# A change to a kernel

A Trainium2 kernel in raw Bass. Each change is traced through the code before it is run; then its result is given, and at the end why.

## The inputs

From the reference program:

~~~python
kernel_name = 'mk_gnn_preln_d4_gnn_r8_56a604'
~~~

The reference program's inputs, by name, type and shape:

~~~text
x: float32 [384, 512]
src: int32 [12672]
dst: int32 [12672]
edge_attr_128: float32 [12672, 128]
edge_type_2: int32 [12672]
L0_gnn_Wq: float32 [512, 512]
L0_gnn_Wk: float32 [512, 512]
L0_gnn_Wv: float32 [512, 512]
L0_gnn_bq: float32 [512]
L0_gnn_bk: float32 [512]
L0_gnn_bv: float32 [512]
L1_gnn_basis1: float32 [30, 512, 512]
L1_gnn_att1: float32 [2, 30]
L1_gnn_gate_w1: float32 [2, 512, 1]
L1_gnn_root1: float32 [512, 512]
L1_gnn_bias1: float32 [512]
L1_gnn_basis2: float32 [30, 512, 512]
L1_gnn_att2: float32 [2, 30]
L1_gnn_gate_w2: float32 [2, 512, 1]
L1_gnn_root2: float32 [512, 512]
L1_gnn_bias2: float32 [512]
L2_gnn_W1: float32 [512, 1024]
L2_gnn_att_src1: float32 [8, 128]
L2_gnn_att_dst1: float32 [8, 128]
L2_gnn_b1: float32 [1024]
L2_gnn_W2: float32 [1024, 512]
L2_gnn_att_src2: float32 [8, 64]
L2_gnn_att_dst2: float32 [8, 64]
L2_gnn_b2: float32 [512]
L3_gnn_W1: float32 [512, 640]
L3_gnn_b1: float32 [512]
L3_gnn_W2: float32 [512, 512]
L3_gnn_b2: float32 [512]
L3_gnn_W_ih: float32 [1536, 512]
L3_gnn_W_hh: float32 [1536, 512]
L3_gnn_b_ih: float32 [1536]
L3_gnn_b_hh: float32 [1536]
L3_gnn_gamma: float32 [512]
L3_gnn_beta: float32 [512]
L3_gnn_run_mean: float32 [512]
L3_gnn_run_var: float32 [512]
~~~

## The kernel

This version passes the check below. Parts that the changes do not touch are left out, as marked.

~~~python
from contextlib import ExitStack
import concourse.bass as bass
import concourse.mybir as mybir
from concourse.alu_op_type import AluOpType as ALU
ACT = mybir.ActivationFunctionType
AX_X = mybir.AxisListType.X
F32 = mybir.dt.float32
F32R = mybir.dt.float32r
BF16 = mybir.dt.bfloat16
F16 = mybir.dt.float16
I32 = mybir.dt.int32
P = 128
N = 384
NT = N // P
F = 512
FC = F // P
E = 12672
ET = E // P
ED = 128
HEADS = 8
D0 = F // HEADS
BASES = 30
REL = 2
# ... lines 24 to 28 left out
ROWS = 4
KP = BASES * ROWS
# ... lines 31 to 33 left out
PB = HALF // ROWS // PM
TB = PB // 4
# ... lines 36 to 49 stand in the diff
            return ctx.enter_context(nc.sbuf_tensor(name, shape, dt))
        def sem(name):
            return ctx.enter_context(nc.semaphore(name))
# ... lines 53 to 55 left out
        ring_p = mixm[:, DS * SLOT:(DS + PS) * SLOT].rearrange("p (k n) -> p k n", k=PS)
        w_mix = [mixm[:, o:o + 4096] for o in (14336, 22528)]
        def w_rows(l, r, c):
# ... lines 59 to 74 stand in the diff
        att = h[:, :, 0:N]
        rows = sb("rows", [P, 3, F])
# ... lines 77 to 79 left out
        ident = sb("ident", [P, P])
        ones = sb("ones", [P, P])
        dst_f = sb("dst_f", [P, ET])
        dstw_f = sb("dstw_f", [P, ET])
# ... lines 84 to 87 left out
        spread = sb("spread", [P, 2, 192])
        gw = sb("gw", [P, 2, FC, REL])
        bqk = sb("bqk", [D0, 2])
# ... lines 91 to 98 left out
        hsum = sb("hsum", [P, FC])
        smax = sb("smax", [P, NT])
        ssum = sb("ssum", [P, NT])
# ... lines 102 to 144 left out
        tmp = node[:, 4608:9216].rearrange("p (q n) -> p q n", q=LB)
        idx = sb("idx", [P, LB // LC, LC], I32)
        pool_mark = sb("pool_mark", [P, 1])
        bn = sb("bn", [P, 5, FC])
        bn_ve = sb("bn_ve", [P, FC])
# ... lines 150 to 175 stand in the diff
        out_sem = sem("out_sem")
        consts = sem("consts")
# ... lines 178 to 180 left out
        sums_ok = sem("sums_ok")
# ... lines 182 to 187 left out
        h_ok = sem("h_ok")
# ... lines 189 to 192 left out
        l0_mm = sem("l0_mm")
        qk_ok = sem("qk_ok")
# ... lines 195 to 203 stand in the diff
        sc_mm = sem("sc_mm")
        sc_ok = sem("sc_ok")
        ex_ok = sem("ex_ok")
# ... lines 207 to 212 left out
        yT_mm = sem("yT_mm")
        yT_ok = sem("yT_ok")
        rg_mm = sem("rg_mm")
# ... lines 216 to 219 left out
        sp_ok = sem("sp_ok")
        x2_ok = sem("x2_ok")
# ... lines 222 to 285 left out
        bank = [ps[:, b, :] for b in range(8)]
        def bank3(b, w):
# ... lines 288 to 298 stand in the diff
        GB = [1, 2, 3, 1, 2, 3, 1, 2, 3]
# ... lines 300 to 322 stand in the diff
            sp.wait_ge(set_ok, 1)
# ... lines 324 to 331 stand in the diff
            sp.dma_start(ga_wT[0], a["ga_w1T"]).then_inc(ld_gaT[0], 16)
            for b in range(24, 2 * PB):
                load_p(b)
# ... lines 335 to 337 left out
            sp.dma_start(ga_b, a["ga_b"].partition_broadcast(P)).then_inc(ld_gab, 16)
            sp.dma_start(b1, a["b1"].partition_broadcast(P)).then_inc(ld_l3, 16)
            sp.wait_ge(mix_done, 4 * BASES)
            sp.dma_start(ga_wT[1], a["ga_w2T"]).then_inc(ld_gaT[1], 16)
            sp.dma_start(ga_w[1], a["ga_w2"]).then_inc(ld_ga[1], 16)
            sp.wait_ge(rg_mm, 2 * NT)
            sp.dma_start(w1a, a["w1a"]).then_inc(ld_l3, 16)
            sp.wait_ge(x2_ok, NT)
            sp.dma_start(b_hh, a["b_hh"].partition_broadcast(P)).then_inc(ld_l3, 16)
# ... lines 347 to 351 left out
            sp.dma_start(b_ih, a["b_ih"].partition_broadcast(P)).then_inc(ld_b3, 16)
            sp.wait_ge(ls_sum, 1)
            def edges(i, first):
                for m in range(LB // LC):
                    if not first:
                        sp.wait_ge(sum_ok, i * LB + (LC * m - LB + LC))
                    at = bass.ds(i * (LB // LC) + m, 1)
                    sp.dma_start(ea[:, m:m + 1, :], a["edge_attr"][:, at, :]).then_inc(ld_ea[m], 16)
                    sp.dma_start(idx[:, m:m + 1, :], a["src_idx"][:, at, :]).then_inc(ld_ea[m], 16)
# ... lines 361 to 363 left out
            with sp.Fori(1, ET // LB) as i:
                edges(i, False)
            for t in range(NT):
                sp.wait_ge(out_ok, t + 1)
                sp.dma_start(out[:, t, :], x[:, t, :]).then_inc(out_sem, 16)
# ... lines 369 to 379 stand in the diff
                           allow_small_or_imprecise_dtypes=True).then_inc(consts, 1)
            def load_d(k):
# ... lines 382 to 388 stand in the diff
                pool.wait_ge(exg_ok, n + 1)
                hd = n % HEADS
                nc.gpsimd.tensor_tensor(ex[:, hd % 3], ex[:, hd % 3], cnt, ALU.mult).then_inc(pg_ok, 1)
# ... lines 392 to 415 left out
        def _(act):
            def ln_act(s, before=None):
                act.wait_ge(ln_var, s + 1)
                nc.scalar.activation(lnv[:], ve[:], ACT.Ln).then_inc(s_step, 1)
                act.wait_ge(s_step, (s if before is None else before) + 1)
                nc.scalar.activation(y0[:], lnv[:], ACT.Exp, scale=-0.5).then_inc(ln_y, 1)
                act.wait_ge(ln_scale, s + 1)
                for t in range(NT):
                    nc.scalar.activation(h[:, t, :], x[:, t, :], ACT.Relu, bias=nbias[:, t:t + 1],
                                         scale=rstd[:, t:t + 1]).then_inc(h_ok, 1)
            def hT_act(s):
                for c in (1, 3):
                    act.wait_ge(hT_mm, FC * s + c + 1)
                    nc.scalar.copy(hT[:, c, :], bank[c][:, 0:N]).then_inc(hT_s, 1)
            def rows_out(n):
                act.wait_ge(p_used, TB * (n + 1))
                l, q = divmod(n, HALF // 64)
                for r in range(REL):
                    to = w_rows(l, r, q // 2)[64 * (q % 2):64 * (q % 2) + 64, :]
                    nc.scalar.copy(to, bank[6 + n % 2][64 * r:64 * r + 64, :]).then_inc(w_cp, 1)
            def relational_act(l):
                act.wait_ge(gate_mm, l + 1)
                nc.scalar.activation(gate[:], bank3(4, REL), ACT.Sigmoid).then_inc(gate_ok, 1)
                for g in range(REL * FC):
                    act.wait_ge(yT_mm, REL * FC * l + g + 1)
# ... lines 441 to 458 stand in the diff
            rows_out(3)
# ... lines 460 to 469 stand in the diff
                act.wait_ge(wa_mm, g + 1)
                kc = FC * (g + 1)
                v = bank[4 + g][:, 0:kc * 16].rearrange("p (c e n) -> p c e n", c=kc, e=2)
                for e in range(2):
                    ins = nc.scalar.copy(wa[g][:, :, 32 * e:32 * e + 8], v[:, :, e, :])
                ins.then_inc(wa_ok, 1)
            def attention_act(g):
                nh = C[g]
                act.wait_ge(aT_mm, g + 1)
                nc.scalar.copy(aT, bank[4][0:40, 0:N]).then_inc(aT_ok, 1)
                nc.scalar.copy(aT_hi[:], bank[4][0:HEADS, 0:N]).then_inc(aT_ok, 1)
                banks, per = hx_banks(g)
# ... lines 482 to 510 left out
            for t in range(NT):
                ins = nc.scalar.activation(tmp[:, t, :], o_ga[1][:, t, :], ACT.Exp, bias=lmax[:, t:t + 1],
                                           accum_out=lsum[:, t:t + 1])
# ... lines 514 to 519 left out
            nc.scalar.activation(bn_y0[:], bn_y0[:], ACT.Exp, scale=-0.5).then_inc(bn_y, 1)
            ln_act(3, 5)
            hT_act(4)
            def window_out(i):
# ... lines 524 to 526 left out
                nc.scalar.copy(zs, bank[7][0:WIN, :]).then_inc(z_ok, 1)
# ... lines 528 to 553 left out
        def _(dve):
            steps = [0]
            def link(ins):
                steps[0] += 1
                ins.then_inc(v_step, 1)
                dve.wait_ge(v_step, steps[0])
            def ln_vec(s, fill=()):
                for t in range(NT):
                    ins = nc.vector.bn_stats(stats[:, t, :], x[:, t, :])
                link(ins)
                for t in range(NT):
                    ins = nc.vector.bn_aggr(mv[:, t, :], stats[:, t, :])
                link(ins)
                nc.vector.tensor_scalar(ve[:], mv[:, :, 1], LN_EPS, None, ALU.add).then_inc(ln_var, 1)
                for u in fill:
                    mix(u)
                dve.wait_ge(ln_y, s + 1)
                link(nc.vector.tensor_tensor(y1[:], y0[:], y0[:], ALU.mult))
                link(nc.vector.tensor_tensor(y1[:], y1[:], ve[:], ALU.mult))
                link(nc.vector.tensor_scalar(y1[:], y1[:], -0.5, 1.5, ALU.mult, ALU.add))
                link(nc.vector.tensor_tensor(rstd[:], y0[:], y1[:], ALU.mult))
                nc.vector.scalar_tensor_tensor(out=nbias[:], in0=mv[:, :, 0], scalar=-1.0, in1=rstd[:],
                                               op0=ALU.mult, op1=ALU.mult).then_inc(ln_scale, 1)
            def hT_vec(s):
                for c in (0, 2):
                    dve.wait_ge(hT_mm, FC * s + c + 1)
                    nc.vector.tensor_copy(hT[:, c, :], bank[c][:, 0:N]).then_inc(hT_v, 1)
            flat = mixc[:].rearrange("p l b r -> p (l b) r")
            def mix(u):
                layer, b = divmod(u, BASES)
                k = u // 2
                dve.wait_ge(ld_d[k % DS], 16 * (k // DS + 1))
                basis = ring_d[:, k % DS, (u % 2) * REL * F:(u % 2 + 1) * REL * F]
                for r in range(REL):
                    acc = w_mix[layer][:, (r * FC + 2) * F:(r * FC + 4) * F]
                    scale = flat[:, u:u + 1, r]
                    if b == 0:
                        nc.vector.tensor_scalar(acc, basis, scale, None, ALU.mult).then_inc(mix_done, 1)
                    else:
                        dve.wait_ge(mix_done, 2 * u + r - 1)
                        nc.vector.scalar_tensor_tensor(out=acc, in0=basis, scalar=scale, in1=acc,
                                                       op0=ALU.mult, op1=ALU.add).then_inc(mix_done, 1)
            def gated(l):
                dve.wait_ge(gate_ok, l + 1)
                for r in range(REL):
                    for t in range(NT):
                        nc.vector.tensor_scalar(gx[:, r, t, :], h[:, t, :], gate[:, t, r:r + 1], None,
                                                ALU.mult).then_inc(gx_ok, 1)
# ... lines 602 to 606 left out
            nc.vector.tensor_scalar(ident[:], iota32[:, 0:P], pidx[:, 0:1], None,
                                    ALU.is_equal).then_inc(ident_ok, 1)
# ... lines 609 to 615 left out
            dve.wait_ge(ld_edge, 16)
            nc.vector.tensor_copy(src_f[:], edge_i[:, 0, :])
            nc.vector.tensor_copy(dst_f[:], edge_i[:, 1, :])
# ... lines 619 to 634 stand in the diff
            dve.wait_ge(out_mm, 1)
            nc.vector.tensor_copy(outside_i[:], bank[5][:, 511:512]).then_inc(out_set, 1)
            hT_vec(0)
# ... lines 638 to 746 stand in the diff
            def attention_vec(g):
                nh = C[g]
                done = g * HEADS
                dve.wait_ge(ac_mm, g + 1)
                nc.vector.tensor_copy(acols[:], bank3(5, 40)).then_inc(ac_ok, 1)
# ... lines 752 to 774 left out
                nc.vector.tensor_tensor(rcols[:, :, :, HEADS:2 * HEADS], rfull[:],
                                        rcols[:, :, :, 0:HEADS].bitcast(F32), ALU.subtract).then_inc(rc_ok, 1)
# ... lines 777 to 815 left out
            nc.vector.tensor_scalar(lmax[:], smax[:], -1.0, None, ALU.mult).then_inc(ls_max, 1)
# ... lines 817 to 833 left out
            nc.vector.tensor_tensor(bn_s[:, 1, :], bn[:, 1, :], bn_y1[:], ALU.subtract).then_inc(bn_ok, 1)
# ... lines 835 to 855 left out
            def lower(i, q):
                dve.wait_ge(hi_ok, i * LB + (q + 1))
                nc.vector.scalar_tensor_tensor(out=m_lo[:, q % 3, :], in0=got[:, q % LB, :], scalar=0.0,
                                               in1=m_hi[:, q % 3, :].bitcast(F32), op0=ALU.max,
                                               op1=ALU.subtract).then_inc(lo_ok, 1)
# ... lines 861 to 872 left out
            def all_messages(width):
                messages(0, True, width)
                with dve.Fori(1, ET // LB) as i:
                    messages(i, False, width)
            with dve.If(strays > 0):
                all_messages(N)
            with dve.Else():
                all_messages(WIN)
            lower(ET // LB - 1, LB - 1)
            dve.wait_ge(sums_ok, 2)
            for c in range(FC):
                nc.vector.tensor_copy(aggT[:, c, :], bank[c][:, PAD:PAD + N]).then_inc(aggT_ok, 1)
            for c in range(FC):
                dve.wait_ge(mT_mm, c + 1)
                nc.vector.scalar_tensor_tensor(out=mT[:, c, :], in0=deg_row[:], scalar=bn[:, 4, c:c + 1],
                                               in1=bank[4 + c][:, 0:N], op0=ALU.mult,
# ... lines 889 to 907 left out
        def _(pe):
            def chain(o, pairs, first=True, last=True):
                for n, (l, r) in enumerate(pairs):
                    ins = nc.tensor.matmul(o, l, r, start=first and n == 0, stop=last and n == len(pairs) - 1)
                return ins
# ... lines 913 to 917 left out
            def attention_vectors(g):
# ... lines 919 to 926 left out
                else:
                    v = bank[5][:, 0:2 * FC * 16].rearrange("p (c e n) -> p c e n", c=2 * FC, e=2)
                    for c in range(2 * FC):
                        for j in range(FC):
                            ins = nc.tensor.matmul(v[:, c, :, 2 * j:2 * j + 2].rearrange("p s e -> p e s"),
                                                   ga_wT[1][:, j, cols(c)], ga_a[1][:, :, j, :],
                                                   start=True, stop=True)
                ins.then_inc(wa_mm, 1)
# ... lines 935 to 941 stand in the diff
                for m in range(PM):
                    j = b % TB * PM + m
                    ins = nc.tensor.matmul(bank[6 + n % 2],
                                           spread[0:KP, b // PB, 60 - ROWS * j:188 - ROWS * j],
                                           ring_p[0:KP, b % PS, m * F:(m + 1) * F], start=j == 0, stop=j == 15)
                ins.then_inc(p_used, 1)
# ... lines 948 to 954 stand in the diff
                for t in range(NT):
                    chain(bank[OB[t]], [(hT[:, c, cols(t)], roots[:, l, c, :]) for c in range(FC)], last=False)
                pe.wait_ge(gx_ok, REL * NT * (l + 1))
                if l == 0:
                    pe.wait_ge(deg_ok, 1)
                for g in range(REL * FC):
                    r, c = divmod(g, FC)
                    cT = (c0T, c1T)[r]
                    if g >= 3:
                        pe.wait_ge(yT_ok, REL * FC * l + g - 2)
                    chain(bank[YB[g]][:, 0:N], [(gx[:, r, j, cols(c)], cT[:, j, :]) for j in range(NT)]
                          ).then_inc(yT_mm, 1)
                for b in fill:
                    mix_rows(b)
                pe.wait_ge(yT_ok, REL * FC * (l + 1))
                if l == 1:
                    attention_vectors(0)
                def products(c, last=False):
                    for t in range(NT):
                        ins = chain(bank[OB[t]], [(yT[:, r * FC + c, cols(t)], w_rows(l, r, c)) for r in range(REL)],
                                    first=False, last=last)
                        if last:
                            ins.then_inc(rg_mm, 1)
                for c in range(2):
                    pe.wait_ge(w_cp, REL * (4 * l + 2 * c + 2))
                    products(c)
                pe.wait_ge(mix_done, 2 * BASES * (l + 1))
# ... lines 982 to 1051 stand in the diff
                    ins = nc.tensor.transpose(bank[j][:, cols(t)], att[:, t, cols(j)], ident[:])
                ins.then_inc(attT_mm, 1)
            mix_rows(13)
            pe.wait_ge(attT_ok, NT)
            for t in range(NT):
                ins = chain(bank3(4, D0)[:, t, :], [(attT[:, j, cols(t)], v7[:, j, :]) for j in range(NT)])
            ins.then_inc(o7_mm, 1)
            chain(bank[5][:, 0:N], [(ones[:], cnt[:, t, :]) for t in range(NT)]).then_inc(deg_mm, 1)
            for b in (14, 15, 16):
                mix_rows(b)
# ... lines 1062 to 1074 stand in the diff
                done = g * HEADS
                pe.wait_ge(wa_ok, 2)
                chain(bank[4][0:40, 0:N], [(wa[g][:, c, :], inT[:, c, :]) for c in range(kc)]).then_inc(aT_mm, 1)
# ... lines 1078 to 1082 left out
                banks, per = hx_banks(g)
# ... lines 1084 to 1130 left out
            pe.wait_ge(h_ok, 3 * NT)
# ... lines 1132 to 1144 left out
            pe.wait_ge(h_ok, 4 * NT)
# ... lines 1146 to 1149 left out
            for t in range(NT):
                chain(bank[4 + t], [(hT[:, c, cols(t)], w1a[:, c, :]) for c in range(FC)]).then_inc(pn_mm, 1)
# ... lines 1152 to 1223 left out
            zeros(range(FC), False).then_inc(sums_ok, 1)
# ... lines 1225 to 1236 left out
def kernel(**inputs):
# ... lines 1238 to 1240 left out
    def get(name):
        return np.asarray(inputs[name])
    def chunks(w):
        return w.reshape(-1, P, w.shape[1]).transpose(1, 0, 2)
    def by_rows(basis):
        return basis.reshape(BASES, PB, PM, ROWS, F).transpose(1, 3, 0, 2, 4).reshape(PB, KP, SLOT)
# ... lines 1247 to 1263 stand in the diff
        "ga_w1T": chunks(get("L2_gnn_W1").T),
        "ga_w2": chunks(get("L2_gnn_W2")),
        "ga_w2T": chunks(get("L2_gnn_W2").T),
        "ga_a1": np.stack([get("L2_gnn_att_src1"), get("L2_gnn_att_dst1")]).transpose(2, 1, 0),
        "ga_a2": np.stack([get("L2_gnn_att_src2"), get("L2_gnn_att_dst2")]).reshape(2, FC, 2, C2).transpose(3, 2, 1, 0),
# ... lines 1269 to 1291 left out
~~~

## The check

Each version is built for the chip and then run in the instruction-level simulator with its race detector on. The run must end, and the outputs must be finite and agree with the reference within bounds. A version can fail by a data race, a semaphore race, a deadlock, NaN or inf, wrong values, a read of memory that it has not written, or a refusal by the build. The simulator fills memory that was never written with NaN and refuses most reads of bytes that still belong to an earlier tile.

## Change 1, to the kernel above

~~~diff
--- before.py
+++ after.py
@@ -36,14 +36,25 @@
 PS, DS = 3, 4
 DB = BASES // 2
 EB = 3
-CB = 18
-CT = -(-ET // CB)
+SR, VR = 6, 8
+NB = 6
+BW = N // NB
+SLACK = 400
+KEY = 1024
 LB = 9
 WIN = 96
 STEP = 32
 PAD = 16
 LAG = 3
 LC = 3
+def blocks_of(t):
+    per = E // NB
+    return [m for m in range(NB) if P * t - SLACK < per * (m + 1) and P * (t + 1) + SLACK > per * m]
+VISITS = [(t, m) for t in range(ET) for m in blocks_of(t)]
+FIRST = [min(v for v, (t, b) in enumerate(VISITS) if b == m) for m in range(NB)]
+LAST = [max(v for v, (t, b) in enumerate(VISITS) if b == m) for m in range(NB)]
+PLAIN = [sum(1 for u in range(v + 1) if u not in LAST) for v in range(len(VISITS))]
+UPTO = [max(v for v, (u, b) in enumerate(VISITS) if u == t) + 1 for t in range(ET)]
 def build(nc, a, out):
     with ExitStack() as ctx:
         def sb(name, shape, dt=F32):
@@ -59,16 +70,16 @@
             return w_mix[l][:, (r * FC + c) * F:(r * FC + c + 1) * F]
         node = sb("node", [P, 10752])
         roots = node[:, 0:4096].rearrange("p (l c n) -> p l c n", l=2, c=FC)
-        wv = node[:, 4096:6144].rearrange("p (c n) -> p c n", c=FC)
-        wqk = node[:, 6144:6656].rearrange("p (c n) -> p c n", c=FC)
+        wvm = node[:, 4096:5888].rearrange("p (c n) -> p c n", c=FC)
+        wqkv = node[:, 5888:6656].rearrange("p (c n) -> p c n", c=FC)
         attT = node[:, 6656:7808].rearrange("p (t n) -> p t n", t=NT)
         qT = node[0:D0, 7808:8192]
         kT = node[0:D0, 8192:8576]
         yT = node[:, 4096:7168].rearrange("p (g n) -> p g n", g=REL * FC)
         gx = node[:, 7168:10240].rearrange("p (r t n) -> p r t n", r=REL, t=NT)
         oh = node[:, 8576:10304].bitcast(BF16)
-        oh_s = oh[:, 0:EB * N].rearrange("p (k n) -> p k n", k=EB)
-        oh_d = oh[:, EB * N:EB * 3 * N].rearrange("p (k e n) -> p k e n", k=EB, e=2)
+        oh_s = oh[:, 0:SR * N].rearrange("p (k n) -> p k n", k=SR)
+        oh_d = oh[:, SR * N:SR * N + VR * 2 * BW].rearrange("p (k e n) -> p k e n", k=VR, e=2)
         x = sb("x", [P, NT, F])
         h = sb("h", [P, NT, F])
         hT = sb("hT", [P, FC, N])
@@ -150,26 +161,25 @@
         bn_y0 = sb("bn_y0", [P, FC])
         bn_y1 = sb("bn_y1", [P, FC])
         bn_s = sb("bn_s", [P, 2, FC])
-        with nc.sbuf_tensor("early", [P, 1216], F32) as early:
-            src_f, dst0_f, dst0w_f, typ0 = (early[:, ET * n:ET * (n + 1)] for n in range(4))
-            start_f = early[:, 4 * ET:5 * ET]
-            edge_i = early[:, 5 * ET:8 * ET].bitcast(I32).rearrange("p (e n) -> p e n", e=3)
-            iota16 = early[:, 8 * ET:8 * ET + N // 2].bitcast(F16)
-            v7 = early[:, 1024:1216].rearrange("p (t n) -> p t n", t=NT)
+        with nc.sbuf_tensor("early", [P, 1472], F32) as early:
+            src_f, v_f, typ0, start_f, lo_f, hi_f = (early[:, ET * n:ET * (n + 1)] for n in range(6))
+            edge_i = early[:, 6 * ET:9 * ET].bitcast(I32).rearrange("p (e n) -> p e n", e=3)
+            keys = early[:, 9 * ET:9 * ET + N].bitcast(F16).rearrange("p (e n) -> p e n", e=2)
+            v7 = early[:, 9 * ET + N:9 * ET + N + NT * D0].rearrange("p (t n) -> p t n", t=NT)
         aT_hi = sb("aT_hi", [HEADS, N], F32R)
         aT_lo = sb("aT_lo", [HEADS, N], F32R)
         rT = sb("rT", [48, N], F32R)
-        rest = sb("rest", [P, 64])
+        rest = sb("rest", [P, 320])
         with nc.sbuf_tensor("mats", [P, 4, NT, N], F32) as mats:
             cnt, cntT, c0T, c1T = (mats[:, i] for i in range(4))
         m_hi = sb("m_hi", [P, 3, F], F32R)
         m_lo = sb("m_lo", [P, 3, F], F32R)
         oh_r = sb("oh_r", [P, 3, N], F32R)
-        c0n, c1n = cntT, node[:, 8576:9728].rearrange("p (t n) -> p t n", t=NT)
         ex = mats[:, 1:4]
         zs = mixm[0:WIN, 3072:3584]
         nodes_dram = nc.dram_tensor("nodes_scratch", (N, F), F32, kind="Internal").ap()
         ld_x, ld_edge, ld_l0, ld_mixc, ld_l1 = (sem(f"ld_{n}") for n in ("x", "edge", "l0", "mixc", "l1"))
+        ld_wvm, ld_row0 = sem("ld_wvm"), sem("ld_row0")
         ld_sp = sem("ld_sp")
         ld_p = [sem(f"ld_p{k}") for k in range(PS)]
         ld_d = [sem(f"ld_d{k}") for k in range(DS)]
@@ -195,9 +205,11 @@
         v_ok = sem("v_ok")
         oh_ok = sem("oh_ok")
         oh_used = sem("oh_used")
-        cntn_ok = sem("cntn_ok")
+        blk_mm = sem("blk_mm")
+        blk_cp = sem("blk_cp")
+        mean_ok = sem("mean_ok")
         cnt_ok = sem("cnt_ok")
-        cntn_mm = sem("cntn_mm")
+        cnt_mm = sem("cnt_mm")
         cntT_ok = sem("cntT_ok")
         deg_mm = sem("deg_mm")
         deg_ok = sem("deg_ok")
@@ -288,11 +300,11 @@
             return bank[b][:, 0:NT * w].rearrange("p (t n) -> p t n", t=NT)
         def cols(t):
             return slice(t * P, (t + 1) * P)
-        CB_T = [0, 1, 2, 0, 1, 2]
         YB = [5, 0, 4, 5, 0, 4, 5, 0]
         OB = [1, 2, 3]
         def hx_banks(g):
             return ([0, 1, 2], 1) if g else ([0, 1, 2, 3, 6, 7], 2)
+        mean = node[:, 5888:5888 + F - D0]
         grz = tmp[:, 0:4, :].rearrange("p (b a) n -> p b (a n)", b=2)
         gn = tmp[:, 4:6, :]
         gd = tmp[:, 6:8, :]
@@ -300,23 +312,17 @@
         block = ctx.enter_context(nc.Block())
         @block.sync
         def _(sp):
+            sp.dma_start(edge_i[:], a["edge"]).then_inc(ld_edge, 16)
             sp.dma_start(x[:], a["x"]).then_inc(ld_x, 16)
-            sp.dma_start(edge_i[:], a["edge"]).then_inc(ld_edge, 16)
+            sp.dma_start(wqkv, a["wqkv"]).then_inc(ld_l0, 16)
+            sp.dma_start(bqk[:], a["bqk"]).then_inc(ld_l0, 16)
+            sp.dma_start(spread[0:KP], a["spread"]).then_inc(ld_sp, 16)
             def load_p(b):
                 if b >= PS:
                     sp.wait_ge(p_used, b - PS + 1)
                 sp.dma_start(ring_p[0:KP, b % PS, :], a["basis_p"][b]).then_inc(ld_p[b % PS], 16)
-            places = spread[:].rearrange("p l (r n) -> p l r n", n=64)
-            sp.wait_ge(sp_ok, 1)
-            for l in range(2):
-                for i in range(ROWS):
-                    sp.dma_start(places[i * BASES:(i + 1) * BASES, l, 0:REL, 60 + i:61 + i], a["att"][l],
-                                 allow_slow_non_contiguous=True).then_inc(ld_sp, 16)
             load_p(0)
-            sp.dma_start(wqk, a["wqk"]).then_inc(ld_l0, 16)
-            sp.dma_start(bqk[:], a["bqk"]).then_inc(ld_l0, 16)
-            sp.dma_start(wv, a["wv"]).then_inc(ld_l0, 16)
-            sp.dma_start(rows[:], a["rows"].partition_broadcast(P)).then_inc(ld_l0, 16)
+            sp.dma_start(wvm, a["wvm"]).then_inc(ld_wvm, 16)
             for b in range(1, PS):
                 load_p(b)
             sp.dma_start(ga_a[0][:], a["ga_a1"]).then_inc(ld_gaa, 16)
@@ -324,8 +330,11 @@
             for e in range(2):
                 sp.dma_start(ga_a[1][e * C2:(e + 1) * C2, e], a["ga_a2"][:, e]).then_inc(ld_gaa, 16)
             sp.dma_start(gw[:], a["gw"]).then_inc(ld_l1, 16)
+            sp.dma_start(rows[:, 1:3], a["rows"][1:3].partition_broadcast(P)).then_inc(ld_l1, 16)
+            for b in range(PS, 8):
+                load_p(b)
             sp.dma_start(roots, a["roots"]).then_inc(ld_l1, 16)
-            for b in range(PS, 24):
+            for b in range(8, 24):
                 load_p(b)
             sp.dma_start(ga_w[0], a["ga_w1"]).then_inc(ld_ga[0], 16)
             sp.wait_ge(rg_mm, NT)
@@ -369,11 +378,19 @@
             sp.wait_ge(out_sem, 16 * NT)
         @block.gpsimd
         def _(pool):
-            nc.gpsimd.memset(spread[:], 0.0).then_inc(sp_ok, 1)
             nc.gpsimd.iota(iota32[:], [[1, N]], base=0, channel_multiplier=0,
                            allow_small_or_imprecise_dtypes=True)
-            nc.gpsimd.iota(iota16[:], [[1, N]], base=0, channel_multiplier=0,
+            nc.gpsimd.iota(keys, [[KEY, 2], [1, N]], base=0, channel_multiplier=0,
                            allow_small_or_imprecise_dtypes=True)
+            for f, end in ((lo_f, 0), (hi_f, 1)):
+                t = 0
+                while t < ET:
+                    edge = min(blocks_of(t)) if end == 0 else max(blocks_of(t)) + 1
+                    u = t
+                    while u < ET and edge == (min(blocks_of(u)) if end == 0 else max(blocks_of(u)) + 1):
+                        u += 1
+                    nc.gpsimd.memset(f[:, t:u], float(BW * edge))
+                    t = u
             nc.gpsimd.iota(start_f[:], [[STEP, ET // LB], [0, LB]], base=-PAD, channel_multiplier=0,
                            allow_small_or_imprecise_dtypes=True)
             nc.gpsimd.iota(pidx[:], [[0, 1]], base=0, channel_multiplier=1,
@@ -382,7 +399,10 @@
                 if k >= DS:
                     pool.wait_ge(mix_done, 4 * (k - DS) + 4)
                 pool.dma_start(ring_d[:, k % DS, :], a["basis_d"][k]).then_inc(ld_d[k % DS], 16)
+            pool.wait_ge(ld_x, 16)
+            pool.dma_start(rows[:, 0], a["rows"][0].partition_broadcast(P)).then_inc(ld_row0, 16)
             pool.dma_start(mixc[:], a["mixc"].partition_broadcast(P)).then_inc(ld_mixc, 16)
+            pool.wait_ge(ld_l0, 32)
             for k in range(2 * DB):
                 load_d(k)
             for n in range(2 * HEADS):
@@ -441,18 +461,34 @@
                     nc.scalar.copy(yT[:, g, :], bank[YB[g]][:, 0:N]).then_inc(yT_ok, 1)
             ln_act(0)
             hT_act(0)
-            act.wait_ge(ld_l0, 64)
-            for n, (t_, b) in enumerate(((qT, 4), (kT, 5))):
+            act.wait_ge(ld_l0, 32)
+            for n, (t_, b) in enumerate(((qT, 0), (kT, 1))):
                 act.wait_ge(l0_mm, n + 1)
                 nc.scalar.activation(t_, bank[b][0:D0, 0:N], ACT.Identity,
                                      bias=bqk[:, n:n + 1]).then_inc(qk_ok, 1)
+            act.wait_ge(l0_mm, 4)
+            nc.scalar.activation(mean, bank[3][:, 0:F - D0], ACT.Identity, scale=1.0 / N).then_inc(mean_ok, 1)
+            def block_out(m):
+                act.wait_ge(blk_mm, m + 1)
+                half = slice(BW * (m % 2), BW * (m % 2) + BW)
+                for e, cT in enumerate((c1T, c0T)):
+                    nc.scalar.copy(cT[half, m // 2, :], bank[4 + m % 2][BW * e:BW * (e + 1), 0:N]).then_inc(blk_cp, 1)
             rows_out(0)
+            block_out(0)
+            block_out(1)
             rows_out(1)
+            block_out(2)
+            block_out(3)
+            block_out(4)
+            rows_out(2)
+            block_out(5)
+            for t in range(NT):
+                act.wait_ge(cnt_mm, t + 1)
+                nc.scalar.copy(cnt[:, t, :], bank[t][:, 0:N]).then_inc(cnt_ok, 1)
             for t in range(NT):
                 act.wait_ge(sc_ok, t + 1)
                 nc.scalar.activation(att[:, t, :], att[:, t, :], ACT.Exp, bias=smax[:, t:t + 1],
-                                     accum_out=ssum[:, t:t + 1]).then_inc(ex_ok, 1)
-            rows_out(2)
+                                     scale=float(D0) ** -0.5, accum_out=ssum[:, t:t + 1]).then_inc(ex_ok, 1)
             act.wait_ge(deg_mm, 1)
             nc.scalar.copy(deg_row[:], bank[5][:, 0:N]).then_inc(deg_ok, 1)
             ln_act(1)
@@ -460,10 +496,10 @@
             hT_act(1)
             relational_act(0)
             rows_out(4)
+            rows_out(5)
             hT_act(2)
-            rows_out(5)
+            rows_out(6)
             relational_act(1)
-            rows_out(6)
             rows_out(7)
             act.wait_ge(set_ok, 1)
             for g in range(2):
@@ -619,16 +655,16 @@
             nc.vector.tensor_copy(typ0[:], edge_i[:, 2, :])
             link(nc.vector.memset(hsum[:], 0.0))
             link(nc.vector.tensor_scalar(typ0[:], typ0[:], 0.0, None, ALU.is_equal))
-            nc.vector.scalar_tensor_tensor(out=dst0_f[:], in0=dst_f[:], scalar=1.0, in1=typ0[:],
-                                           op0=ALU.add, op1=ALU.mult)
+            nc.vector.scalar_tensor_tensor(out=v_f[:], in0=typ0[:], scalar=float(KEY), in1=dst_f[:],
+                                           op0=ALU.mult, op1=ALU.add)
+            nc.vector.tensor_tensor(lo_f[:], dst_f[:], lo_f[:], ALU.is_lt)
+            nc.vector.tensor_tensor(hi_f[:], dst_f[:], hi_f[:], ALU.is_ge)
             link(nc.vector.tensor_tensor(dstw_f[:], dst_f[:], start_f[:], ALU.subtract))
-            nc.vector.tensor_scalar(dst0_f[:], dst0_f[:], -1.0, None, ALU.add)
-            link(nc.vector.scalar_tensor_tensor(out=dst0w_f[:], in0=dstw_f[:], scalar=1.0, in1=typ0[:],
-                                                op0=ALU.add, op1=ALU.mult))
+            nc.vector.tensor_tensor(lo_f[:], lo_f[:], hi_f[:], ALU.add)
             link(nc.vector.tensor_scalar(typ0[:], dstw_f[:], 0.0, None, ALU.is_lt))
-            nc.vector.tensor_scalar(dst0w_f[:], dst0w_f[:], -1.0, None, ALU.add)
             link(nc.vector.scalar_tensor_tensor(out=typ0[:], in0=dstw_f[:], scalar=float(WIN - 1), in1=typ0[:],
                                                 op0=ALU.is_gt, op1=ALU.add))
+            link(nc.vector.tensor_tensor(typ0[:], typ0[:], lo_f[:], ALU.add))
             nc.vector.reduce_sum(outside[:], typ0[:], AX_X).then_inc(out_cnt, 1)
             dve.wait_ge(ld_x, 16)
             ln_vec(0)
@@ -638,109 +674,105 @@
             dve.wait_ge(hT_v, 2)
             dve.wait_ge(hT_s, 2)
             nc.vector.reduce_sum(hsum[:], hT[:], AX_X).then_inc(hsum_ok, 1)
-            dve.wait_ge(ld_mixc, 16)
-            mix(0)
-            dve.wait_ge(ld_l0, 64)
-            dve.wait_ge(l0_mm, 3)
-            for t in range(NT):
-                nc.vector.tensor_tensor(v7[:, t, :], bank3(0, D0)[:, t, :], rows[:, 0, F - D0:F], ALU.add)
-            dve.wait_ge(l0_mm, 4)
-            mean = gx[:, 0, 0, 0:F - D0]
-            link(nc.vector.scalar_tensor_tensor(out=mean, in0=bank[1][:, 0:F - D0], scalar=1.0 / N,
-                                                in1=rows[:, 0, 0:F - D0], op0=ALU.mult, op1=ALU.add))
-            dve.wait_ge(h_ok, NT)
-            for t in range(NT):
-                ins = nc.vector.tensor_tensor(x[:, t, 0:F - D0], x[:, t, 0:F - D0], mean, ALU.add)
-            ins.then_inc(v_ok, 1)
-            def one_hot(q, used, at, width):
-                of_all, of_0 = (dstw_f, dst0w_f) if width == WIN else (dst_f, dst0_f)
-                k = q % EB
-                if used is not None:
-                    dve.wait_ge(oh_used, used)
-                nc.vector.tensor_scalar(oh_s[:, k, :], iota16[:], src_f[:, at], None, ALU.is_equal)
-                for e, d in enumerate((of_all, of_0)):
-                    ins = nc.vector.tensor_scalar(oh_d[:, k, e, 0:width], iota16[:, 0:width], d[:, at], None,
-                                                  ALU.is_equal)
-                ins.then_inc(oh_ok, 1)
+            def make_s(k, at):
+                nc.vector.tensor_scalar(oh_s[:, k, :], keys[:, 0, :], src_f[:, at], None, ALU.is_equal)
+            def make_d(k, m, at):
+                nc.vector.tensor_scalar(oh_d[:, k], keys[:, :, BW * m:BW * (m + 1)], v_f[:, at], None,
+                                        ALU.is_equal).then_inc(oh_ok, 1)
+            def visited(v):
+                if v in LAST:
+                    dve.wait_ge(blk_mm, LAST.index(v) + 1)
+                else:
+                    dve.wait_ge(oh_used, PLAIN[v])
             dve.wait_ge(out_set, 1)
             strays = dve.value_load(outside_i[0:1, 0:1])
             with dve.If(strays > 0):
-                for q in range(EB):
-                    one_hot(q, None, slice(q, q + 1), N)
-                with dve.Fori(1, ET // EB) as i:
+                for m in range(NB):
                     for q in range(EB):
-                        one_hot(q, i * EB + (q - EB + 1), bass.ds(i * EB + q, 1), N)
-                for u in range(1, 20):
-                    mix(u)
+                        if m:
+                            dve.wait_ge(oh_used, m * ET + q - EB + 1)
+                        make_s(q, slice(q, q + 1))
+                        make_d(q, m, slice(q, q + 1))
+                    with dve.Fori(1, ET // EB) as i:
+                        for q in range(EB):
+                            dve.wait_ge(oh_used, i * EB + (m * ET + q - EB + 1))
+                            make_s(q, bass.ds(i * EB + q, 1))
+                            make_d(q, m, bass.ds(i * EB + q, 1))
             with dve.Else():
-                for q in range(ET):
-                    one_hot(q, q - EB + 1 if q >= EB else None, slice(q, q + 1), WIN)
-                    if q % 5 == 4:
-                        mix(q // 5 + 1)
-            dve.wait_ge(sums_ok, 1)
-            for j in range(NT):
-                nc.vector.tensor_copy(cnt[:, j, :], bank[j][:, PAD:PAD + N]).then_inc(cntn_ok, 1)
-            for j in range(NT):
-                nc.vector.tensor_copy(c0n[:, j, :], bank[3 + j][:, PAD:PAD + N]).then_inc(cnt_ok, 1)
-            dve.wait_ge(cnt_ok, NT)
-            dve.wait_ge(cntn_ok, NT)
-            for t in range(NT):
-                ins = nc.vector.tensor_scalar(att[:, t, :], cnt[:, t, :], 0.5, None, ALU.is_gt)
-            link(ins)
-            nc.vector.tensor_tensor(c1n[:], cnt[:], c0n[:], ALU.subtract).then_inc(cnt_ok, 1)
-            for t in range(NT):
+                for v, (t, m) in enumerate(VISITS):
+                    if m == blocks_of(t)[0]:
+                        if t >= SR:
+                            visited(UPTO[t - SR] - 1)
+                        make_s(t % SR, slice(t, t + 1))
+                    if v >= VR:
+                        visited(v - VR)
+                    make_d(v % VR, m, slice(t, t + 1))
+            def both_types(k):
+                dve.wait_ge(blk_cp, 4 * (k + 1))
+                nc.vector.tensor_tensor(cntT[:, k, :], c0T[:, k, :], c1T[:, k, :], ALU.add).then_inc(cntT_ok, 1)
+            both_types(0)
+            both_types(1)
+            dve.wait_ge(ld_row0, 16)
+            dve.wait_ge(l0_mm, 3)
+            for t in range(NT):
+                ins = nc.vector.tensor_tensor(v7[:, t, :], bank3(2, D0)[:, t, :], rows[:, 0, F - D0:F], ALU.add)
+            ins.then_inc(v_ok, 1)
+            both_types(2)
+            for t in range(NT):
+                dve.wait_ge(cnt_ok, t + 1)
                 dve.wait_ge(sc_mm, t + 1)
-                link(nc.vector.scalar_tensor_tensor(out=att[:, t, :], in0=bank[3 + t][:, 0:N],
-                                                    scalar=float(D0) ** -0.5, in1=att[:, t, :],
-                                                    op0=ALU.mult, op1=ALU.mult))
+                link(nc.vector.scalar_tensor_tensor(out=att[:, t, :], in0=cnt[:, t, :], scalar=0.5,
+                                                    in1=bank[3 + t][:, 0:N], op0=ALU.is_gt, op1=ALU.mult))
                 link(nc.vector.reduce_max(smax[:, t:t + 1], att[:, t, :], AX_X))
-                nc.vector.tensor_scalar(smax[:, t:t + 1], smax[:, t:t + 1], -1.0, None,
+                nc.vector.tensor_scalar(smax[:, t:t + 1], smax[:, t:t + 1], -float(D0) ** -0.5, None,
                                         ALU.mult).then_inc(sc_ok, 1)
-            mix(20)
-            for n in range(REL * NT):
-                dve.wait_ge(cntn_mm, n + 1)
-                nc.vector.tensor_copy((c0T, c1T)[n // NT][:, n % NT, :], bank[CB_T[n]][:, 0:N]).then_inc(cntT_ok, 1)
+            dve.wait_ge(mean_ok, 1)
+            link(nc.vector.tensor_tensor(mean, mean, rows[:, 0, 0:F - D0], ALU.add))
+            for t in range(NT):
+                nc.vector.tensor_tensor(x[:, t, 0:F - D0], x[:, t, 0:F - D0], mean, ALU.add)
             for j in range(NT):
                 dve.wait_ge(attT_mm, j + 1)
                 nc.vector.tensor_copy(attT[:, j, :], bank[j][:, 0:N]).then_inc(attT_ok, 1)
             dve.wait_ge(ex_ok, NT)
             link(nc.vector.reciprocal(srec[:], ssum[:]))
-            mix(21)
+            dve.wait_ge(ld_mixc, 16)
+            mix(0)
             dve.wait_ge(o7_mm, 1)
             for t in range(NT):
                 ins = nc.vector.scalar_tensor_tensor(out=x[:, t, F - D0:F], in0=bank3(4, D0)[:, t, :],
                                                      scalar=srec[:, t:t + 1], in1=x[:, t, F - D0:F],
                                                      op0=ALU.mult, op1=ALU.add)
             link(ins)
-            ln_vec(1, (22,))
-            mix(23)
+            ln_vec(1, (1,))
+            mix(2)
             hT_vec(1)
-            mix(24)
+            mix(3)
             gated(0)
+            dve.wait_ge(ld_l1, 48)
             for t in range(NT):
                 nc.vector.tensor_tensor(x[:, t, :], x[:, t, :], rows[:, 2, :], ALU.add)
-            for u in range(25, 36):
+            for u in range(4, 34):
                 mix(u)
             for t in range(NT):
                 dve.wait_ge(rg_mm, t + 1)
                 link(nc.vector.tensor_tensor(h[:, t, :], bank[OB[t]], rows[:, 1, :], ALU.add))
                 nc.vector.tensor_scalar(h[:, t, :], h[:, t, :], 0.0, None, ALU.max).then_inc(h2_ok, 1)
-            mix(36)
+            mix(34)
             hT_vec(2)
-            mix(37)
+            mix(35)
             gated(1)
-            for u in range(38, 60):
+            for u in range(36, 60):
                 mix(u)
-            for t in range(NT):
-                dve.wait_ge(rg_mm, NT + t + 1)
-                nc.vector.tensor_tensor(x[:, t, :], x[:, t, :], bank[OB[t]], ALU.add).then_inc(x2_ok, 1)
-            link(nc.vector.tensor_tensor(cntT[:], c0T[:], c1T[:], ALU.add))
+            dve.wait_ge(yT_mm, 2 * REL * FC)
             for t in range(NT):
                 nc.vector.tensor_tensor(cnt[:, t, cols(t)], cnt[:, t, cols(t)], ident[:], ALU.add)
                 ins = nc.vector.tensor_tensor(cntT[:, t, cols(t)], cntT[:, t, cols(t)], ident[:], ALU.add)
             link(ins)
             nc.vector.tensor_scalar(far, cntT, 0.5, FAR, ALU.is_lt, ALU.mult)
             nc.vector.memset(hx[0][:, :, :, C1], 1.0)
+            for t in range(NT):
+                dve.wait_ge(rg_mm, NT + t + 1)
+                nc.vector.tensor_tensor(x[:, t, :], x[:, t, :], bank[OB[t]], ALU.add).then_inc(x2_ok, 1)
             dve.wait_ge(x2_ok, NT)
             ln_vec(2)
             hT_vec(3)
@@ -935,7 +967,7 @@
             def mix_rows(b):
                 n = b // TB
                 if b == 0:
-                    pe.wait_ge(ld_sp, 32 * ROWS)
+                    pe.wait_ge(ld_sp, 16)
                 if b % TB == 0 and n >= 2:
                     pe.wait_ge(w_cp, REL * (n - 1))
                 pe.wait_ge(ld_p[b % PS], 16 * (b // PS + 1))
@@ -948,7 +980,7 @@
             def relational(l, fill):
                 pe.wait_ge(hT_v, 2 * (l + 2))
                 pe.wait_ge(hT_s, 2 * (l + 2))
-                pe.wait_ge(ld_l1, 32)
+                pe.wait_ge(ld_l1, 48)
                 for t in range(NT):
                     ins = chain(bank3(4, REL)[:, t, :], [(hT[:, c, cols(t)], gw[:, l, c, :]) for c in range(FC)])
                 ins.then_inc(gate_mm, 1)
@@ -982,70 +1014,72 @@
                 products(2)
                 products(3, True)
             pe.wait_ge(ident_ok, 1)
-            mix_rows(0)
             pe.wait_ge(out_cnt, 1)
             nc.tensor.matmul(bank[5][:, 511:512], ones[:], outside[:], start=True, stop=True).then_inc(out_mm, 1)
             pe.wait_ge(h_ok, NT)
             transpose_h()
             pe.wait_ge(hT_v, 2)
             pe.wait_ge(hT_s, 2)
-            pe.wait_ge(ld_l0, 64)
-            chain(bank[4][0:D0, 0:N], [(wqk[:, c, 0:D0], hT[:, c, :]) for c in range(FC)]).then_inc(l0_mm, 1)
-            chain(bank[5][0:D0, 0:N], [(wqk[:, c, D0:2 * D0], hT[:, c, :]) for c in range(FC)]
-                  ).then_inc(l0_mm, 1)
-            for t in range(NT):
-                ins = chain(bank3(0, D0)[:, t, :], [(hT[:, c, cols(t)], wv[:, c, F - D0:F]) for c in range(FC)])
+            pe.wait_ge(ld_l0, 32)
+            for n in range(2):
+                chain(bank[n][0:D0, 0:N], [(wqkv[:, c, D0 * n:D0 * (n + 1)], hT[:, c, :]) for c in range(FC)]
+                      ).then_inc(l0_mm, 1)
+            for t in range(NT):
+                ins = chain(bank3(2, D0)[:, t, :], [(hT[:, c, cols(t)], wqkv[:, c, 2 * D0:3 * D0])
+                                                    for c in range(FC)])
             ins.then_inc(l0_mm, 1)
+            mix_rows(0)
             pe.wait_ge(hsum_ok, 1)
-            chain(bank[1][:, 0:F - D0], [(hsum[:, c:c + 1].to_broadcast([P, P]), wv[:, c, 0:F - D0])
+            pe.wait_ge(ld_wvm, 16)
+            chain(bank[3][:, 0:F - D0], [(hsum[:, c:c + 1].to_broadcast([P, P]), wvm[:, c, :])
                                          for c in range(FC)]).then_inc(l0_mm, 1)
-            mix_rows(1)
-            mix_rows(2)
             def zeros(banks, first):
                 for b in banks:
                     ins = nc.tensor.matmul(bank[b], zero[:, 0:1].to_broadcast([P, P]),
                                            zero[:, 0:1].to_broadcast([P, 512]), start=first, stop=not first)
                 return ins
-            def count(q, made, at, width):
-                k = q % EB
-                pe.wait_ge(oh_ok, made)
-                for j in range(NT):
-                    for e in range(2):
-                        ins = nc.tensor.matmul(bank[3 * e + j][:, at], oh_s[:, k, cols(j)],
-                                               oh_d[:, k, e, 0:width], start=False, stop=False)
-                ins.then_inc(oh_used, 1)
-            pe.wait_ge(qk_ok, 2)
-            pe.wait_ge(v_ok, 1)
+            def count(s, k, m, first, last):
+                for_s, for_d = oh_s[:, s, :], oh_d[:, k].rearrange("p e n -> p (e n)")
+                return nc.tensor.matmul(bank[4 + m % 2][:, 0:N], for_d, for_s, start=first, stop=last)
             pe.wait_ge(out_set, 1)
-            zeros(range(6), True)
             strays = pe.value_load(outside_i[0:1, 0:1])
             with pe.If(strays > 0):
-                with pe.Fori(0, ET // EB) as i:
-                    for q in range(EB):
-                        count(q, i * EB + (q + 1), slice(PAD, PAD + N), N)
-                for b in range(3, 11):
-                    mix_rows(b)
+                early_rows = {0: range(1, 4), 2: range(4, 8), 5: range(8, 12)}
+                for m in range(NB):
+                    for b in early_rows.get(m, ()):
+                        mix_rows(b)
+                    if m >= 2:
+                        pe.wait_ge(blk_cp, 2 * (m - 1))
+                    zeros([4 + m % 2], True)
+                    with pe.Fori(0, ET // EB) as i:
+                        for q in range(EB):
+                            pe.wait_ge(oh_ok, i * EB + (m * ET + q + 1))
+                            count(q, q, m, False, False).then_inc(oh_used, 1)
+                    zeros([4 + m % 2], False).then_inc(blk_mm, 1)
             with pe.Else():
-                for q in range(ET):
-                    count(q, q + 1, slice(q // LB * STEP, q // LB * STEP + WIN), WIN)
-                    if q % 12 == 11:
-                        mix_rows(3 + q // 12)
-            zeros(range(6), False).then_inc(sums_ok, 1)
+                mix_rows(1)
+                mix_rows(2)
+                for v, (t, m) in enumerate(VISITS):
+                    if v == FIRST[m] and m >= 2:
+                        pe.wait_ge(blk_cp, 2 * (m - 1))
+                    pe.wait_ge(oh_ok, v + 1)
+                    ins = count(t % SR, v % VR, m, v == FIRST[m], v == LAST[m])
+                    ins.then_inc(blk_mm if v == LAST[m] else oh_used, 1)
+                    if v + 1 == UPTO[t] and t % 10 == 9:
+                        mix_rows(3 + t // 10)
+            pe.wait_ge(qk_ok, 2)
+            pe.wait_ge(mean_ok, 1)
+            pe.wait_ge(v_ok, 1)
+            for k in range(NT):
+                pe.wait_ge(cntT_ok, k + 1)
+                for t in range(NT):
+                    ins = nc.tensor.transpose(bank[t][:, cols(k)], cntT[:, k, cols(t)], ident[:])
+                    if k == NT - 1:
+                        ins.then_inc(cnt_mm, 1)
+                pe.wait_ge(blk_cp, (4, 10, 12)[k])
+                nc.tensor.matmul(bank[3 + k][:, 0:N], qT[:, cols(k)], kT, start=True, stop=True).then_inc(sc_mm, 1)
+            mix_rows(12)
             pe.wait_ge(cnt_ok, NT)
-            for t in range(NT):
-                nc.tensor.matmul(bank[3 + t][:, 0:N], qT[:, cols(t)], kT, start=True, stop=True).then_inc(sc_mm, 1)
-            mix_rows(11)
-            pe.wait_ge(cntn_ok, NT)
-            pe.wait_ge(cnt_ok, NT + 1)
-            for r, c_n in enumerate((c0n, c1n)):
-                for t in range(NT):
-                    if r == 1:
-                        pe.wait_ge(cntT_ok, t + 1)
-                    for j in range(NT):
-                        ins = nc.tensor.transpose(bank[CB_T[r * NT + t]][:, cols(j)], c_n[:, j, cols(t)], ident[:])
-                    ins.then_inc(cntn_mm, 1)
-            mix_rows(12)
-            pe.wait_ge(cntT_ok, REL * NT)
             pe.wait_ge(ex_ok, NT)
             for j in range(NT):
                 for t in range(NT):
@@ -1062,13 +1096,14 @@
             pe.wait_ge(h_ok, 2 * NT)
             transpose_h()
             mix_rows(17)
-            relational(0, (18, 19))
-            for b in (20, 21, 22):
-                mix_rows(b)
+            relational(0, range(18, 24))
+            mix_rows(24)
+            mix_rows(25)
             pe.wait_ge(h2_ok, NT)
             transpose_h()
-            mix_rows(23)
-            relational(1, range(24, 32))
+            mix_rows(26)
+            mix_rows(27)
+            relational(1, range(28, 32))
             attention_vectors(1)
             def attention(g):
                 nh, kc, inT = C[g], FC * (g + 1), (oT if g else hT)
@@ -1247,17 +1282,22 @@
     def by_pairs(basis):
         return basis.reshape(DB, 2, 2, P, F).transpose(0, 3, 1, 2, 4).reshape(DB, P, SLOT)
     basis = [get("L1_gnn_basis1"), get("L1_gnn_basis2")]
+    spread = np.zeros((ROWS, BASES, 2, 3, 64), np.float32)
+    for l in range(2):
+        for i in range(ROWS):
+            spread[i, :, l, 0:REL, 60 + i] = get(f"L1_gnn_att{l + 1}").T
+    spread = spread.reshape(KP, 2, 192)
     lay = {
         "x": chunks(get("x")),
         "edge": np.stack([get(n).reshape(ET, P).T for n in ("src", "dst", "edge_type_2")], axis=1),
-        "wqk": chunks(np.concatenate([get("L0_gnn_Wq")[:, F - D0:], get("L0_gnn_Wk")[:, F - D0:]], axis=1)),
+        "wqkv": chunks(np.concatenate([get(f"L0_gnn_W{n}")[:, F - D0:] for n in "qkv"], axis=1)),
         "bqk": np.stack([get("L0_gnn_bq")[F - D0:], get("L0_gnn_bk")[F - D0:]], axis=1),
-        "wv": chunks(get("L0_gnn_Wv")),
+        "wvm": chunks(get("L0_gnn_Wv")[:, :F - D0]),
         "rows": np.stack([get("L0_gnn_bv"), get("L1_gnn_bias1"), get("L1_gnn_bias2")]),
         "mixc": np.stack([get("L1_gnn_att1").T, get("L1_gnn_att2").T]),
         "gw": np.stack([get(f"L1_gnn_gate_w{l}")[:, :, 0].reshape(REL, FC, P).transpose(2, 1, 0) for l in (1, 2)], axis=1),
         "roots": np.stack([chunks(get("L1_gnn_root1")), chunks(get("L1_gnn_root2"))], axis=1),
-        "att": np.stack([get("L1_gnn_att1").T, get("L1_gnn_att2").T])[..., None],
+        "spread": spread,
         "basis_p": np.concatenate([by_rows(b[:, :HALF]) for b in basis]),
         "basis_d": np.concatenate([by_pairs(b[:, HALF:]) for b in basis]),
         "ga_w1": chunks(get("L2_gnn_W1")),
~~~

### Trace

1. Hunks in order.
- Constants: SR, VR, NB, BW and VISITS/FIRST/LAST/PLAIN/UPTO replace CB/CT.
- node aliases: wvm, wqkv; oh_s has 6 slots, oh_d 8. early grows to 1472, rest to 320. c0n/c1n removed.
- Semaphores: cntn_ok/cntn_mm out; blk_mm, blk_cp, mean_ok, cnt_mm, ld_wvm, ld_row0 in.
- sync: host-built spread, reordered loads, rows split. gpsimd: keys, lo_f/hi_f, row 0 DMA.
- ACT: q/k from banks 0/1, mean from bank 3, block_out from banks 4/5, cnt copies, exp scale.
- DVE: v_f, visit loop, both_types, new mix numbering, `yT_mm` wait before cnt/cntT/far/hx[0].
- PE: per-block count, transposes for cnt, mix_rows moved; the first `zeros(range(6), ...)` pair removed.
- Host: wqkv, wvm, spread.

2. Space inside aliases. early: 9*99 = 891, keys 384 words give 1275, v7 192 gives 1467, below 1472. aT_hi + aT_lo + rT + rest = 1152 + 320 = 1472, so mats starts past early. node: wvm 4*448 = 1792 ends at 5888; wqkv 4*192 = 768 ends at 6656. oh has 3456 bf16; 6*384 + 8*128 = 3328 fits.

3. Keys. `iota(keys, [[KEY, 2], [1, N]])` reaches 1407, exact in fp16. v_f = typ0*1024 + dst, so e=0 is type 1 and e=1 is type 0; `enumerate((c1T, c0T))` matches. Are lo_f/hi_f raced on DVE? v_f, lo_f and hi_f precede a `link`, the lo_f add precedes the next `link`, and typ0 is overwritten only after v_f's reader was linked. The memsets precede the pidx iota on the pool queue; the DVE wait for consts is in left-out lines.

4. Visit loop. per = 2112. Block 0 runs t=0..19, block 1 ends t=36, block 2 t=29..52, block 3 t=46..69, block 4 t=62..85, block 5 t=79..98. Blocks m and m+2 never overlap, so banks 4 and 5 hold one group each; start=True on the first visit clears that bank's bits, as the Trainium skill's PSUM page states. Slot reuse: v=8 waits for visit 0 through oh_used PLAIN[0]=1; a LAST visit increments blk_mm instead and `visited` waits for `LAST.index(v) + 1`. The counts agree. In the strays branch, m=1, q=0 waits oh_used 99-3+1 = 97, the count after tile 96 used slot 0. Closed.

5. Can ACT, PE and sync block each other? ACT runs rows_out(0) at p_used 4 (mix_rows(3) at t=9), block_out(0) after t=19, block_out(1) after t=36, rows_out(1) at p_used 8 (mix_rows(7) at t=49). PE at t=62 waits blk_cp 6, block_out(2), which is available since block 2 ended at t=52. At t=79 blk_cp 8 needs block 3, ended t=69. rows_out(2) needs p_used 12, reached at t=89, and block_out(5) follows. mix_rows(8) needs w_cp 2. The roots load needs p_used 5, reached at t=19. Strays branch: rows 1-3, 4-7, 8-11 come before the waits on blk_cp at m=2 and m=5. No cycle.

6. PSUM banks. q/k/v/mean use banks 0-3 after `hT_v` 2 and `hT_s` 2. The later transposes into banks 0-2 wait qk_ok 2 and v_ok 1; bank 3 waits mean_ok. Score matmuls in banks 4 and 5 wait blk_cp 10 and 12, the copies of blocks 4 and 5. attT transposes wait cnt_ok NT. Bank 5 column 511 is read before out_set. Closed.

7. x is updated without the removed `dve.wait_ge(h_ok, NT)`. Is ACT still reading x? mean_ok comes from ACT after l0_mm 4, which PE issued after h_ok NT, so the wait carries it. mean overlays wqkv, whose last PE reader precedes l0_mm 4. Closed.

8. Values. cT stays [dst, block, src]; cnt by transposing cntT is [src, dst], as before. Score: mask times raw score, max times -scale, Exp with scale, the same softmax. Host spread equals the old placement, row i*30+basis, column 60+i. mix covers 0, 1, 2, 3, 4..33, 34, 35, 36..59: all 60. mix_done reaches 60 before rg_mm is awaited. mix_rows covers 0..31: 0-11, 12, 13-16, 17, 18-23, 24-27, 28-31.

9. Removed blocks and their increments. The old PE text had `zeros(range(6), False).then_inc(sums_ok, 1)` after counting, and old DVE `dve.wait_ge(sums_ok, 1)`. Both go; the new code increments blk_mm instead. Who else uses sums_ok? The untouched DVE tail after all_messages has `dve.wait_ge(sums_ok, 2)`, and the untouched PE tail has `zeros(range(FC), False).then_inc(sums_ok, 1)`. Before: 1 from counting + 1 from the messages = 2. After: only the last increment, once, outside both If arms, so sums_ok ends at 1. Could another line supply it? No added line in the diff increments sums_ok. A left-out increment ahead of the final zeros would have made the old wait for 2 pass before them, so up to there the old count fits exactly two.

10. Consequence: DVE stops at that wait before copying aggT. No aggT_ok follows, so the mT and GRU work cannot go on, out_ok does not arrive, and sync waits for ever in `sp.wait_ge(out_ok, t + 1)`. This holds on both arms of strays, on every schedule.

11. Remaining: the hx[0] memset and far now run before rg_mm 2*NT, after yT_mm 16. cnt and cntT have no printed reader left then; where far and hx[0] lie is in left-out lines, so no finding rests there. rows[:,1:3] reads are covered by ld_l1 48 and rows[:,0] by ld_row0.

12. Weighing: the block counting traces clean, and the one certain fault is the lost sums_ok increment, which starves the kept wait for 2. The forecast is a hang near the end of the run, after the message sums; an overlap through the moved hx[0] memset is only a possibility.

Verdict before the run: it deadlocks (chance of passing: 4 in 100).

### Result

The version deadlocked.

~~~text
DeadlockException: Deadlock detected!
simulate(): machine quiescent with 23 timeline(s) still parked — deadlock:
  core 0 I-1029: parked on SemWait { wait: SyncWait { sync_type: semaphore, id: 234, ant_name: Some("gs_v"), wait_mode: sem_ge_imm, wait_value: Some(1), wait_reg: None }, receive_overhead_ns: 8 }
  core 0 I-209: parked on SemWait { wait: SyncWait { sync_type: semaphore, id: 238, ant_name: Some("out_ok"), wait_mode: sem_ge_imm, wait_value: Some(1), wait_reg: None }, receive_overhead_ns: 0 }
  core 0 I-3252: parked on SemWait { wait: SyncWait { sync_type: semaphore, id: 120, ant_name: Some("sums_ok"), wait_mode: sem_ge_imm, wait_value: Some(2), wait_reg: None }, receive_overhead_ns: 7 }
[cut]
~~~

## Trying a fix

Step 9 found this fault: I-3252, parked on `sums_ok` for 2, is the kept vector wait, and only the tail `zeros` increments it. Parked `gs_v` and `out_ok` waits likely follow, as step 10 says; the message is cut. The wait must ask for 1.

~~~diff
--- before.py
+++ after.py
@@ -912,5 +912,5 @@
                 all_messages(WIN)
             lower(ET // LB - 1, LB - 1)
-            dve.wait_ge(sums_ok, 2)
+            dve.wait_ge(sums_ok, 1)
             for c in range(FC):
                 nc.vector.tensor_copy(aggT[:, c, :], bank[c][:, PAD:PAD + N]).then_inc(aggT_ok, 1)
~~~

The tail `zeros(range(FC), False)` gives `sums_ok` its single increment after all message matmuls, so a wait for 1 still orders the `aggT` copies behind them and now can be met. The printed text has no other user of `sums_ok`; a left-out wait for 2 would hang again. Wrong values or an overlap hidden behind the hang remain possible, but the run had already gone through the counting, attention and message phases. Chance of passing: 88 in 100.

The patched version passed the check.

The run confirms that one increment and a wait for 1 suffice in the simulator; the patched version was not run on a chip. The patch cures the fault, adds no order and gives up no overlap or part of the change. That the tail `zeros` follows the message matmuls, and that no left-out line waits for 2, rested on left-out lines; the pass supports both. No printed line shows another place to mend.

## Why change 1 failed

The rule comes from the code: a `wait_ge` passes only if enough increments of its semaphore exist. Before the change, the deleted `zeros(range(6), False).then_inc(sums_ok, 1)` supplied the first of the two that the DVE tail counts.

A chip would hang as well, because nothing else raises the semaphore; the Trainium skill's page on debugging hangs lists an unsatisfiable semaphore wait as a usual cause.

The trace in hindsight. The trace's verdict was right, and by the real cause. Steps 9 and 10 decided it, and both hold.

The recounts hold: the block ranges end at t = 19, 36, 52, 69, 85 and 98, `early` needs 1467 of 1472 words, the one-hot rings need 3328 of 3456 elements, and `PLAIN[0]` is 1.

Step 9 partly inferred from the old passing count that no left-out line increments `sums_ok`; the hang itself supports this. Step 3 left the `consts` wait to unseen lines. Step 11 left the placement of `far` and `hx[0]` open; the patched version has the same early writes and passes, so the check finds no fault in them.

To carry over. When a change removes an increment of a semaphore, for example by moving a phase's completion signal to a new one, list every remaining wait on the old semaphore and recount the increments left, since later cumulative thresholds in untouched lines may still include the deleted one.
